# A change to a kernel

A Trainium2 kernel in raw Bass. Each change is traced through the code before it is run; then its result is given, and at the end why.

## The inputs

From the reference program:

~~~python
kernel_name = 'mk_adaln_d1_jaxref_r8_b87bcb'
_drawn_inputs = setup_inputs
def setup_inputs(seed: int=0):
    np.random.seed(seed)
    _w = jnp.asarray
    def _L0_attn_setup():
        import jax, jax.numpy as jnp
        import numpy as np
        NHEAD = 8
        ATTN_EPS = 1e-06
        LN_EPS = 1e-05
        def _layernorm(y, g, b):
            mu = jnp.mean(y, axis=-1, keepdims=True)
            var = jnp.var(y, axis=-1, keepdims=True)
            return (y - mu) * jax.lax.rsqrt(var + LN_EPS) * g + b
        key = jax.random.key(seed)
        ks = jax.random.split(key, 6)
        B, L, D = (2, 1024, 128)
        s = 1.0 / np.sqrt(D)
        return {'x': jax.random.normal(ks[0], (B, L, D), jnp.float32), 'Wq': jax.random.normal(ks[1], (D, D), jnp.float32) * s, 'Wm': jax.random.normal(ks[2], (D, D), jnp.float32) * s, 'W1': jax.random.normal(ks[3], (D, 2 * D), jnp.float32) * s, 'W2': jax.random.normal(ks[4], (2 * D, D), jnp.float32) * (1.0 / np.sqrt(2 * D)), 'g1': jnp.ones((D,), jnp.float32), 'b1': jnp.zeros((D,), jnp.float32), 'g2': jnp.ones((D,), jnp.float32), 'b2': jnp.zeros((D,), jnp.float32)}
    _L0_attn_in = _L0_attn_setup()
    def _L0_ffn_setup():
        import jax, jax.numpy as jnp
        import numpy as np
        key = jax.random.key(seed)
        k0, k1, k2, k3 = jax.random.split(key, 4)
        B, S, D, F, E = (8, 256, 128, 256, 8)
        x = jax.random.normal(k0, (B, S, D), dtype=jnp.float32)
        Wg = jax.random.normal(k1, (D, E), dtype=jnp.float32) * 0.02
        W1 = jax.random.normal(k2, (E, D, F), dtype=jnp.float32) * 0.02
        W2 = jax.random.normal(k3, (E, F, D), dtype=jnp.float32) * 0.02
        return {'x': x, 'Wg': Wg, 'W1': W1, 'W2': W2}
    _L0_ffn_in = _L0_ffn_setup()
    _L0_c = _w((lambda *s: np.random.randn(*s).astype(np.float32) * 0.05)(2, 128))
    _L0_wmod = _w((lambda *s: np.random.randn(*s).astype(np.float32) * 0.05)(128, 6 * 128) * 128 ** (-0.5))
    _d = {'L0_attn_x': _L0_attn_in['x'], 'L0_attn_Wq': _L0_attn_in['Wq'], 'L0_attn_Wm': _L0_attn_in['Wm'], 'L0_attn_W1': _L0_attn_in['W1'], 'L0_attn_W2': _L0_attn_in['W2'], 'L0_attn_g1': _L0_attn_in['g1'], 'L0_attn_b1': _L0_attn_in['b1'], 'L0_attn_g2': _L0_attn_in['g2'], 'L0_attn_b2': _L0_attn_in['b2'], 'L0_ffn_Wg': _L0_ffn_in['Wg'], 'L0_ffn_W1': _L0_ffn_in['W1'], 'L0_ffn_W2': _L0_ffn_in['W2'], 'L0_c': _L0_c, 'L0_wmod': _L0_wmod}
    _x0 = _d['L0_attn_x']
    _d['L0_attn_x'] = jax.random.normal(jax.random.fold_in(jax.random.key(seed), 1), (2, 2048, 128), dtype=_x0.dtype)
    del _x0
    return _d
def setup_inputs(seed=0):
    import zlib
    import numpy as np
    out = dict(_drawn_inputs(seed))
    spreads = {'L0_attn_g1': (1.0, 0.2),
     'L0_attn_b1': (0.0, 0.334),
     'L0_attn_g2': (1.0, 0.2),
     'L0_attn_b2': (0.0, 0.332)}
    factors = {'L0_ffn_Wg': 8.0, 'L0_ffn_W1': 8.0, 'L0_ffn_W2': 8.0}
    for name, (base, spread) in spreads.items():
        noise = np.random.default_rng([zlib.crc32(name.encode()), seed]).standard_normal(out[name].shape)
        drawn = base * np.exp(spread * noise) if base else spread * noise
        out[name] = jnp.asarray(drawn.astype(out[name].dtype))
    for name, factor in factors.items():
        out[name] = (out[name] * factor).astype(out[name].dtype)
    return out
~~~

## The kernel

This version passes the check below. Parts that the changes do not touch are left out, as marked.

~~~python
from contextlib import ExitStack
import concourse.bass as bass
from concourse import mybir
F32 = mybir.dt.float32
BF16 = mybir.dt.bfloat16
I32 = mybir.dt.int32
ALU = mybir.AluOpType
ACT = mybir.ActivationFunctionType
AX = mybir.AxisListType
P = 128
B, L, D = 2, 2048, 128
H, HD = 8, 16
E, F = 8, 256
CAP = B * L // E
TB = L // P
NT = B * TB
GT = 4
G = NT // GT
GB = G // B
W = GT * P
LN_EPS = 1e-5
# ... lines 22 to 28 left out
NI = NT - GT + E - 1
R = NT - GT
RW = 4
RY = 4
AHEAD = 10
NP = NT - GT
# ... lines 35 to 42 stand in the diff
def build(nc, x, Wq, Wm, W1, W2, g1, b1, g2, b2, Wg, EW1, EW2, c, wmod, table, out):
    with ExitStack() as ctx:
        ctx.enter_context(nc.allow_low_precision(reason="sums kept in bf16 are whole numbers up to 256, which it holds exactly"))
        def sb(name, shape, dt=F32):
            return ctx.enter_context(nc.sbuf_tensor(name, shape, dt))
# ... lines 48 to 51 left out
        x_sb = sb("x_sb", [P, NT, D])
        featT = sb("featT", [P, NT * P])
# ... lines 54 to 58 left out
        wg = sb("wg", [P, E]); wmod_sb = sb("wmod_sb", [P, 6 * D]); cT = sb("cT", [P, B])
# ... lines 60 to 64 left out
        ident = sb("ident", [P, P]); ones = sb("ones", [P, P]); same16 = sb("same16", [P, P])
        before = sb("before", [P, P], BF16); bmo = sb("bmo", [P, P], BF16); onesb = sb("onesb", [P, P], BF16)
# ... lines 67 to 69 left out
        blockE = sb("blockE", [P, B * E], BF16); rev = sb("rev", [P, B, E, TB], BF16)
        iotaj = sb("iotaj", [P, NI])
        eidx = sb("eidx", [P, E]); segmask = sb("segmask", [P, NT * E], BF16)
        ec = sb("ec", [P, B]); siluT = sb("siluT", [P, B]); siluB = sb("siluB", [P, B, P])
        colm = sb("colm", [P, 4, B])
        saB = sb("saB", [P, B, P])
# ... lines 76 to 81 stand in the diff
        xn = rows2[:, 0, :, :].rearrange("p (g t) d -> p g t d", t=GT); h2T = sb("h2T", [P, 2, W]); hT = scr[:, 20:28, :].rearrange("p (a t) d -> p a (t d)", t=GT); ex = sb("ex", [P, 2, W])
        ksp = sb("ksp", [P, G]); ksum = sb("ksum", [P, B]); ksel = sb("ksel", [P, B, H]); kdiag = sb("kdiag", [P, B, P])
        gts = sb("gts", [P, B, P]); kvt = sb("kvt", [P, B, P]); mall = sb("mall", [P, B, D + F])
        z = sb("z", [P, 2, GT * H]); qp = scr[:, 12:20, :].rearrange("p (a t) d -> p a (t d)", t=GT); qT = sb("qT", [P, 2, W])
        hid = sb("hid", [P, 2, 2, W]); ssq = sb("ssq", [P, RY, 2 * GT]); yv = sb("yv", [P, RY, 2 * GT]); yr = sb("yr", [P, RY, 2 * GT])
        u1 = scr[:, 0:12, :].rearrange("p (a t) d -> p a t d", t=GT); u2 = sb("u2", [P, 2, GT, D]); t2 = sb("t2", [P, GT, D])
        sqj = sb("sqj", [P, 2, 2 * GT, D], BF16)
        mx = sb("mx", [P, B, TB]); pr = sb("pr", [P, B, E, TB]); pe_ = sb("pe_", [P, B, E, TB]); sm = sb("sm", [P, B, TB])
        prT = sb("prT", [P, B * P]); khi = sb("khi", [P, B * P]); ki = sb("ki", [P, 2, B * P], I32); klo = sb("klo", [P, B * P])
# ... lines 91 to 134 left out
        eh = u2[:, 0, :, :].rearrange("p (k a) d -> p k (a d)", k=2)
        ehd = tuple(v[:, :, :] for v in (ex, qT))
        accd = u2[:, 1, :, :]
# ... lines 138 to 140 left out
        pT, pF, pQ0, pQ1, pH0, pH1, pG, pL = (psum(n) for n in ("pT", "pF", "pQ0", "pQ1", "pH0", "pH1", "pG", "pL"))
        pQ, pH, pGL = (pQ0, pQ1), (pH0, pH1), (pG, pL)
        names = """ld_c ld_mod ld_wq ld_attn ld_moe consts
# ... lines 144 to 151 stand in the diff
            xt_ready xt_done up_ready eh_done y_ready y_free gsel_done sum_done digits dve pool
            ld_w1d up_d gelu_d down_d copy_d acc_d out_d stored_d""".split()
        S = {n: sem(n) for n in names}
# ... lines 155 to 159 left out
        def experts_of(engine, i):
            _, values = nc.values_load_multi_w_load_instructions(eid[0:1, i:min(i + RQ, NI)], engines=[engine])
            return [nc.s_assert_within(v, max(0, k - NP + 1), min(k, E - 1),
                                       skip_runtime_bounds_check_because="a piece's expert is counted from the experts' ends on the chip and"
                                                                         " lies between these for any input")
                    for k, v in enumerate(values, i)]
        def y2_bank(g):
            return pG if g == G - 1 else pQ1
        def kv_bank(b):
            return (pH0, pL)[b][:, 0:P]
        def mall_bank(b):
# ... lines 171 to 176 stand in the diff
            return r.unsqueeze(1).to_broadcast([P, GT, D])
        @block.sync
        def _(sp):
            xv = x.rearrange("b (p t) d -> b p t d", p=P)
            tv = table.rearrange("(b p t) c -> b p t c", b=B, p=P)
            sp.dma_start(bgroup(x_sb, 0), xv[0, :, 0:GT, :]).then_inc(ld_x[0], 16)
# ... lines 183 to 185 left out
            for g in range(1, G):
                t0 = g % GB * GT
                if g > 1 and weights:
                    dst, src = weights.pop(0)
                    sp.dma_start(dst, src).then_inc(S["ld_attn"], 16)
                sp.dma_start(bgroup(x_sb, g), xv[g // GB, :, t0:t0 + GT, :]).then_inc(ld_x[g], 16)
# ... lines 192 to 194 left out
            for g in range(G):
                t0 = g % GB * GT
                sp.wait_ge(S["x1_done"], g + 1)
                sp.dma_start(tv[g // GB, :, t0:t0 + GT, D:2 * D], bgroup(x_sb, g)).then_inc(S["tab_done"], 16)
                if g < DG:
                    sp.wait_ge(S["h2t_done"], g + 1)
                    sp.dma_start(tv[g // GB, :, t0:t0 + GT, 0:D], bgroup(h2, g)).then_inc(S["tab_done"], 16)
                else:
                    sp.dma_start(tv[g // GB, :, t0:t0 + GT, 0:D], bgroup(x_sb, g)).then_inc(S["tab_done"], 16)
# ... lines 204 to 217 left out
        def _(gp):
            n = 0
            def link(ins):
                nonlocal n
                n += 1
                ins.then_inc(S["pool"], 1)
                gp.wait_ge(S["pool"], n)
# ... lines 225 to 229 left out
            def rsqrt(dst, src, tmp, scale, eps, width):
                link(gp.tensor_scalar(tmp, src, scale, eps, ALU.mult, ALU.add))
                return gp.tensor_tensor(dst, tmp, neghalf[:, 0:width], ALU.pow)
            def rs_a(g):
                gp.wait_ge(S["stats1"], g + 1)
                rsqrt(rs[:, g, :], mv[:, g, :, 1], ve[:, g, :], 1.0, LN_EPS, GT).then_inc(S["rs1"], 1)
# ... lines 236 to 296 left out
            def qprime(g):
                gp.wait_ge(S["z_done"], g + 1)
                if g >= 2:
                    gp.wait_ge(S["tq"], g - 1)
                gp.wait_ge(S["ft_done"], g + 1)
                gp.tensor_tensor(qp[:, g % 2, :].rearrange("p (t c) -> p t c", c=HD),
                                 bgroup(feat, g).rearrange("p t (h c) -> p (t h) c", c=HD),
                                 z[:, g % 2, :].unsqueeze(2).to_broadcast([P, GT * H, HD]), ALU.mult).then_inc(S["qp_done"], 1)
            def yrs(g):
                gp.wait_ge(S["sq1"], g + 1)
                gp.wait_ge(S["sq2"], g + 1)
                if g >= RY:
                    gp.wait_ge(S["x1_done"], g - RY + 1)
                rsqrt(yr[:, g % RY, :], ssq[:, g % RY, :], yv[:, g % RY, :], 1.0 / D, LN_EPS, 2 * GT).then_inc(S["yr_done"], 1)
# ... lines 311 to 341 stand in the diff
            gp.wait_ge(S["slots_done"], 1)
            def gather(t):
# ... lines 344 to 353 left out
        def _(act):
            n = 0
            act.dma_start(cT[:, :], c.rearrange("b d -> d b"), allow_slow_non_contiguous=True).then_inc(S["ld_c"], 16)
            act.dma_start(wg[:, :], Wg).then_inc(S["ld_attn"], 16)
# ... lines 358 to 360 left out
            act.activation(ec[:, :], cT[:, :], ACT.Exp, scale=-1.0).then_inc(S["silu_exp"], 1)
            act.wait_ge(S["cols_ready"], 1)
            def a_hT(g):
# ... lines 364 to 367 left out
                act.activation(hT[:, g % 2, :], pT[:, :], ACT.Identity, bias=colm[:, 0, b:b + 1],
                               scale=colm[:, 1, b:b + 1]).then_inc(S["hT_done"], 1)
            def a_exp(g):
# ... lines 371 to 373 left out
                act.activation(ex[:, g % 2, :], pQ[g % 2][:, :], ACT.Relu, scale=-1.0).then_inc(S["neg_done"], 1)
                act.wait_ge(S["neg_done"], g + 1)
                act.activation(ex[:, g % 2, :], ex[:, g % 2, :], ACT.Exp, scale=-1.0).then_inc(S["exp_done"], 1)
            def a_ft(g):
                act.wait_ge(S["tf"], g + 1)
                act.copy(bgroup(feat, g), pF[:, :].rearrange("p (t d) -> p t d", d=D)).then_inc(S["ft_done"], 1)
            def a_gts(b):
                act.wait_ge(S["gt_done"], GB * (b + 1))
                act.copy(gts[:, b, :], pGL[b][:, 0:P]).then_inc(S["gts_done"], 1)
            def a_mall(b):
                act.wait_ge(S["mall_ready"], b + 1)
                act.copy(mall[:, b, :], mall_bank(b)).then_inc(S["mall_done"], 1)
            for s in range(G + 2):
# ... lines 387 to 401 left out
                if s == 4:
                    act.copy(modr[:, :, 4 * D:5 * D], lv[:, :, D:2 * D]).then_inc(S["rows_read"], 1)
# ... lines 404 to 406 left out
                if s == 5:
# ... lines 408 to 411 left out
                    act.copy(wmT[:, :], pH0[:, 0:P]).then_inc(S["wmT_done"], 1)
                    act.wait_ge(S["qb_ready"], 1)
                    act.copy(qbias[:, :, :].rearrange("p b d -> p (b d)"), pH1[:, 0:2 * P]).then_inc(S["prep_done"], 1)
                if s == 6:
                    act.wait_ge(S["wmw1_ready"], 1)
                    act.copy(wmx[:, D:D + F], pH0[:, 0:F]).then_inc(S["wmx_done"], 1)
# ... lines 418 to 421 left out
            def a_qT(g):
                act.wait_ge(S["tq"], g + 1)
                if g >= 2:
                    act.wait_ge(S["m1_ready"], g - 1)
                act.copy(qT[:, g % 2, :], pF[:, :]).then_inc(S["qT_done"], 1)
            def a_relu(g):
                act.wait_ge(S["m1_ready"], g + 1)
                if g >= 2:
                    act.wait_ge(S["y2_ready"], g - 1)
                act.activation(hid[:, g % 2, 0, :], pH0[:, :], ACT.Relu)
                act.activation(hid[:, g % 2, 1, :], pH1[:, :], ACT.Relu).then_inc(S["relu0"], 1)
            def a_square(g, k, ready, done):
                act.wait_ge(S[ready], g + 1)
                if g >= RY:
                    act.wait_ge(S["yr_done"], g - RY + 1)
                for t in range(GT):
                    last = act.activation(sqj[:, g % 2, k * GT + t, :], (y2_bank(g) if k else pQ0)[:, t * D:(t + 1) * D], ACT.Square,
# ... lines 439 to 474 stand in the diff
                    a_mall(1)
# ... lines 476 to 482 stand in the diff
                for b, ts in SOFT[part]:
# ... lines 484 to 491 stand in the diff
                if e >= 2:
                    act.wait_ge(S["down_d"], e - 1)
                act.activation(ehd[e % 2][:, k % 2, :], up_bank(k)[:, :], ACT.Gelu).then_inc(S["gelu_d"], 1)
# ... lines 495 to 502 stand in the diff
                act.wait_ge(S["keys"], k + 1)
                if n:
                    act.wait_ge(S["digits"], 2 * n)
                keys = (khi, klo)[k]
                for j in range(DV, NC):
                    last = act.activation(junk[:, j, :], keys[:, :], ACT.Sign, bias=cur[:, k, j:j + 1], scale=-1.0,
                                          accum_out=cnt[:, j:j + 1])
                last.then_inc(S["acounts"], 1)
                if n == 0:
                    act.wait_ge(S["low_ready"], 1)
                    act.copy(klo[:, :], ki[:, 1, :]).then_inc(S["klo_ready"], 1)
# ... lines 514 to 534 left out
            def a_xt(t):
                act.wait_ge(S["xt_ready"], t + 1)
                act.copy(xt[:, t, :], (pT, pF)[t % 2][:, 0:P]).then_inc(S["xt_done"], 1)
# ... lines 538 to 550 left out
        def _(te):
# ... lines 552 to 554 left out
            for n, j in enumerate((0, 1, 3, 4)):
                mm = te.matmul(pG[:, 2 * n:2 * n + 2], wmod_sb[:, j * D:(j + 1) * D], siluT[:, :], start=True, stop=True)
            mm.then_inc(S["mod_cols"], 1)
            def p_tx(g):
# ... lines 559 to 561 left out
                for t in range(GT):
                    mm = te.transpose(pT[:, t * P:(t + 1) * P], xn[:, g, t, :], ident[:, :])
                mm.then_inc(S["tx"], 1)
# ... lines 565 to 569 left out
            def p_tf(g):
# ... lines 571 to 573 left out
                for t in range(GT):
                    mm = te.transpose(pF[:, t * P:(t + 1) * P], featT[:, (g * GT + t) * P:(g * GT + t + 1) * P], ident[:, :])
                mm.then_inc(S["tf"], 1)
            def p_gt(g):
                b = g // GB
                te.wait_ge(S["ft_done"], g + 1)
                for t in range(GT):
                    mm = te.matmul(pGL[b][:, 0:P], xn[:, g, t, :], feat[:, g * GT + t, :],
                                   start=(g % GB == 0 and t == 0), stop=(g % GB == GB - 1 and t == GT - 1))
                mm.then_inc(S["gt_done"], 1)
# ... lines 584 to 591 left out
            def p_den(g):
                b = g // GB
                if g >= 1:
                    te.wait_ge(S["z_done"], g)
                for t in range(GT):
                    mm = te.matmul(pG[:, t * H:(t + 1) * H], featT[:, (g * GT + t) * P:(g * GT + t + 1) * P],
                                   ksel[:, b, :], start=True, stop=True)
                mm.then_inc(S["den_ready"], 1)
            def p_tq(g):
                te.wait_ge(S["qp_done"], g + 1)
                if g >= 1:
                    te.wait_ge(S["qT_done"], g)
                for t in range(GT):
                    mm = te.transpose(pF[:, t * P:(t + 1) * P], qp[:, g % 2, t * P:(t + 1) * P], ident[:, :])
                mm.then_inc(S["tq"], 1)
            def p_rows(b):
                te.matmul(pH[b][:, 0:512], siluB[:, b, :], wmod_sb[:, 0:512], start=True, stop=True).then_inc(S["mod_rows"], 1)
            for s in range(G + 2):
# ... lines 610 to 622 left out
                if s == 2:
                    for b in range(B):
                        mm = te.matmul(pL[:, b * 256:(b + 1) * 256], siluB[:, b, :], wmod_sb[:, 512:768], start=True, stop=True)
                    mm.then_inc(S["mod_rows"], 1)
                if s == G - 1:
                    te.wait_ge(S["prep_done"], 1)
# ... lines 629 to 633 left out
                if 0 <= s - 3 < G:
                    if s - 3 == GB:
                        te.wait_ge(S["rows_read"], 1)
                    p_gt(s - 3)
                if s == 5:
                    te.wait_ge(S["rows_read"], 1)
                    te.wait_ge(S["ld_attn"], 16 * 8)
                    te.transpose(pH0[:, 0:P], wm[:, :], ident[:, :]).then_inc(S["wmT_ready"], 1)
                    te.wait_ge(S["sums_ready"], 1)
                    for b in range(B):
                        mm = te.matmul(pH1[:, b * P:(b + 1) * P], saB[:, b, :], wq[:, :], start=True, stop=True)
                    mm.then_inc(S["qb_ready"], 1)
# ... lines 646 to 651 stand in the diff
            p_gt(G - 1)
            def p_y1(g):
                b = g // GB
                te.wait_ge(S["qT_done"], g + 1)
                if g % GB == 0:
                    te.wait_ge(S["mall_done"], b + 1)
                if g >= 1:
                    te.wait_ge(S["u1_done"], g)
                for t in range(GT):
                    mm = te.matmul(pQ0[:, t * D:(t + 1) * D], qT[:, g % 2, t * P:(t + 1) * P], mall[:, b, 0:D],
                                   start=True, stop=True)
# ... lines 663 to 668 stand in the diff
            def p_y2(g):
                te.wait_ge(S["relu0"], g + 1)
                if g == G - 1:
                    te.wait_ge(S["z_done"], G)
                elif g >= 1:
                    te.wait_ge(S["u2_done"], g)
                for t in range(GT):
                    for f in range(2):
                        mm = te.matmul(y2_bank(g)[:, t * D:(t + 1) * D], hid[:, g % 2, f, t * P:(t + 1) * P], w2[:, f, :],
# ... lines 678 to 710 stand in the diff
                if 0 <= s - 1 < G:
                    p_tq(s - 1)
                if s == 3:
# ... lines 714 to 739 stand in the diff
                if h == 0:
                    te.wait_ge(S["gelu_d"], 2 * e + 2)
                    if e:
                        te.wait_ge(S["copy_d"], e)
                for t in range(2 * h, 2 * h + 2):
                    for f in range(2):
                        mm = te.matmul(pQ0[:, t * D:(t + 1) * D], ehd[e % 2][:, f, t * P:(t + 1) * P], ew[:, e, f * D:(f + 1) * D],
                                       start=(f == 0), stop=(f == 1), skip_group_check=True)
                if h == 1:
                    mm.then_inc(S["down_d"], 1)
# ... lines 750 to 754 left out
            def p_prt(b):
                te.wait_ge(S["probs"], b + 1)
# ... lines 757 to 766 stand in the diff
                    te.wait_ge(S["digits"], 2 * n)
                te.matmul(pG[:, 0:NC - 1], onesb[:, :], fill[:, :], start=True, stop=False, skip_group_check=True)
# ... lines 769 to 772 left out
                step, *what = between[n]
                step(*what)
            te.matmul(pL[:, 0:B * E], onesb[:, :], shift[:, 0, :], start=True, stop=False, skip_group_check=True)
            te.wait_ge(S["thr_bits"], 1)
            te.matmul(pG[:, 0:E], thi[:, 0:1].bitcast(F32).to_broadcast([P, P]), ident[:, 0:P:HD], start=True, stop=True)\
# ... lines 778 to 801 left out
            for q, m in enumerate(QUARTERS):
                te.wait_ge(S["hi_ready"], q + 1)
                for t in range(2 * at, 2 * (at + m)):
                    mm = te.matmul(pG[:, 0:2 * NP], ohlo[:, t // 2, :, t % 2], ohi[:, t // 2, :, :, t % 2].rearrange("p v j -> p (v j)"),
# ... lines 806 to 809 left out
            mm.then_inc(S["inv_ready"], 1)
# ... lines 811 to 815 left out
            def p_xt(t):
                te.wait_ge(gathered[t], 16)
                te.transpose((pT, pF)[t % 2][:, 0:P], row[:, t, 0:D], ident[:, :]).then_inc(S["xt_ready"], 1)
            experts = []
            def p_up(i):
# ... lines 821 to 825 left out
                for f in range(2):
                    mm = te.matmul(pH[i % 2][:, f * P:(f + 1) * P], wcur[:, i % RW, f * P:(f + 1) * P],
                                   xt[:, bass.ds(i - e, 1), :], start=True, stop=True)
                mm.then_inc(S["up_ready"], 1)
                return e
            def p_down(i, e):
                te.wait_ge(S["eh_done"], i + 1)
                te.wait_ge(S["y_free"], i + 1)
                for f in range(2):
                    mm = te.matmul(pQ[i % 2][:, 0:D], eh[:, i % 2, f * P:(f + 1) * P], ew[:, bass.ds(e, 1), f * D:(f + 1) * D],
# ... lines 836 to 839 left out
            def p_weights(h):
                te.wait_ge(S["ohw_ready"], h + 1)
                for t in range(h * NP // 2, (h + 1) * NP // 2):
                    mm = te.matmul(pL[:, 0:3 * NI], ohlo[:, t // 2, :, t % 2], ohw[:, t // 2, :, :, t % 2].rearrange("p v j -> p (v j)"),
                                   start=(t == 0), stop=(t == NP - 1))
                mm.then_inc(S["inv_ready"], 1)
# ... lines 846 to 858 left out
        def _(dve):
            n = 0
            def link(ins):
                nonlocal n
                n += 1
                ins.then_inc(S["dve"], 1)
                dve.wait_ge(S["dve"], n)
# ... lines 866 to 901 left out
            link(dve.tensor_copy(colm[:, :, :].rearrange("p j b -> p (j b)"), pG[:, 0:8]))
            dve.tensor_scalar(colm[:, 1, :], colm[:, 1, :], 1.0, None, ALU.add)
            dve.tensor_scalar(colm[:, 3, :], colm[:, 3, :], 1.0, None, ALU.add).then_inc(S["cols_ready"], 1)
            dve.wait_ge(S["cols_ready"], 1)
            v_stats1(2)
            v_xn1(1)
            def weight_sums():
# ... lines 909 to 914 stand in the diff
            def clamp(dst, v):
                link(dve.tensor_scalar(sgn[:, :, :], v, 0.0, 2.0, ALU.is_ge, ALU.mult))
                link(dve.scalar_tensor_tensor(dst, sgn[:, :, :], 1.0, v, ALU.subtract, ALU.mult))
                link(dve.tensor_scalar(dst, dst, 0.25, None, ALU.max))
                link(dve.scalar_tensor_tensor(dst, sgn[:, :, :], 1.0, dst, ALU.subtract, ALU.mult))
# ... lines 920 to 934 left out
            def prep_gb():
                clamp(gbR[:, :, :], modr[:, :, 4 * D:5 * D])
                dve.tensor_tensor(dgb[:, :], gbR[:, 1, :], gbR[:, 0, :], ALU.subtract)
            def v_ksum(b):
                dve.wait_ge(S["feat_done"], GB * (b + 1))
                link(dve.reduce_sum(ksum[:, b:b + 1], ksp[:, b * GB:(b + 1) * GB], AX.X))
                dve.tensor_scalar(ksel[:, b, :], same16[:, 0:P:HD], ksum[:, b:b + 1], None, ALU.mult)
                dve.tensor_scalar(kdiag[:, b, :], ident[:, :], ksum[:, b:b + 1], None, ALU.mult).then_inc(S["ks_done"], 1)
# ... lines 943 to 948 stand in the diff
                link(dve.tensor_tensor(t2[:, :, :], xn[:, g], row4(rA[:, b, :]), ALU.mult))
                link(dve.tensor_tensor(t2[:, :, :], t2[:, :, :], row4(rD[:, b, :]), ALU.add))
                link(dve.tensor_tensor(bgroup(x_sb, g), bgroup(x_sb, g), t2[:, :, :], ALU.add))
            for s in range(G + 1):
# ... lines 953 to 960 left out
                if s == GB + 1:
                    dve.wait_ge(S["consts"], 2)
                    v_ksum(0)
                    prep_rows()
# ... lines 965 to 970 stand in the diff
                dve.wait_ge(S["den_ready"], g + 1)
                if g >= 2:
                    dve.wait_ge(S["qp_done"], g - 1)
                link(dve.tensor_scalar(z[:, g % 2, :], pG[:, 0:GT * H], ATTN_EPS, None, ALU.add))
                dve.reciprocal(z[:, g % 2, :], z[:, g % 2, :]).then_inc(S["z_done"], 1)
            def v_u1(g):
                dve.wait_ge(S["sq1"], g + 1)
                dve.tensor_tensor(u1[:, g % 3], pQ0[:, :].rearrange("p (t d) -> p t d", d=D), row4(rB[:, g // GB, :]),
                                  ALU.mult).then_inc(S["u1_done"], 1)
            def v_u2(g):
# ... lines 981 to 988 stand in the diff
                for u, n in ((u1[:, g % 3], 0), (u2[:, g % 2], GT)):
                    for t in range(GT):
                        x1 = x_sb[:, g * GT + t, :]
                        last = dve.scalar_tensor_tensor(x1, u[:, t, :], yr[:, g % RY, n + t:n + t + 1], x1, ALU.mult, ALU.add)
                    if n == 0:
                        link(last)
# ... lines 995 to 1030 stand in the diff
                t0, t1 = SOFT_TILES[part]
                dve.wait_ge(S["exp2"], part + 1)
                for b, ts in SOFT[part]:
                    last = dve.tensor_reduce(sm[:, b, ts], pe_[:, b, :, ts].rearrange("p e t -> p t e"), AX.X, ALU.add)
                link(last)
                link(dve.reciprocal(smt[:, t0:t1], smt[:, t0:t1]))
                for b, ts in SOFT[part]:
                    width = ts.stop - ts.start
                    last = dve.tensor_tensor(pr[:, b, :, ts], pe_[:, b, :, ts], sm[:, b, ts].unsqueeze(1).to_broadcast([P, E, width]),
                                             ALU.mult)
                last.then_inc(S["probs"], 1)
            def v_key(b):
                cs = slice(b * P, (b + 1) * P)
# ... lines 1044 to 1068 stand in the diff
                if s == 1:
                    v_ksum(1)
                    prep_scales()
                    v_acc(0)
                if s == 2:
                    v_acc(1)
                if s == 3:
                    v_kvt(1)
# ... lines 1077 to 1085 stand in the diff
                if 0 <= s - 3 < G:
                    v_u2(s - 3)
                if 2 <= s <= 3:
# ... lines 1089 to 1095 stand in the diff
                return dve.tensor_reduce(t, src.rearrange("p b e t -> p b t e"), AX.X, op)
            def b_et(t):
# ... lines 1098 to 1109 stand in the diff
            v_key(1).then_inc(S["keys"], 1)
            dve.wait_ge(S["keys"], 1)
            steps = pH1[:, 0:2 * ROUNDS * NC].rearrange("p (k r c) -> p k r c", k=2, c=NC)
            pre = pH1[:, 2 * ROUNDS * NC:2 * ROUNDS * NC + NC]
            def search(keys, k):
                for r in range(ROUNDS):
                    n = k * ROUNDS + r
                    for j in range(1, DV):
                        last = dve.tensor_scalar(junk[:, j, :], keys, cur[:, k, j:j + 1], None, ALU.is_lt, ALU.add,
# ... lines 1119 to 1124 left out
                    if n == 0:
                        dve.tensor_scalar(ki[:, 1, :], bits, LOW - 1, None, ALU.bitwise_and).then_inc(S["low_ready"], 1)
# ... lines 1127 to 1136 left out
            dve.scalar_tensor_tensor(klo[:, :], khi[:, :], cur[:, 0, 0:1], klo[:, :], ALU.subtract, ALU.add).then_inc(S["keys"], 1)
            dve.wait_ge(S["keys"], 2)
# ... lines 1139 to 1186 left out
            for m in QUARTERS:
                bs, ts = slice(at, at + m), slice(2 * at, 2 * (at + m))
# ... lines 1189 to 1213 left out
            for h in range(2):
                bs, ts = slice(h * half, (h + 1) * half), slice(2 * h * half, 2 * (h + 1) * half)
# ... lines 1216 to 1300 left out
~~~

## The check

Each version is built for the chip and then run in the instruction-level simulator with its race detector on. The run must end, and the outputs must be finite and agree with the reference within bounds. A version can fail by a data race, a semaphore race, a deadlock, NaN or inf, wrong values, a read of memory that it has not written, or a refusal by the build. The simulator fills memory that was never written with NaN and refuses most reads of bytes that still belong to an earlier tile.

## Change 1, to the kernel above

~~~diff
--- before.py
+++ after.py
@@ -35,8 +35,8 @@
 NB = NP // 2
 QUARTERS = (4, 4, 3, 3)
 DG = G - 1
-SOFT = (((0, slice(0, TB)), (1, slice(0, TB - 2 * GT))), ((1, slice(TB - 2 * GT, TB)),))
-SOFT_TILES = ((0, NT - 2 * GT), (NT - 2 * GT, NT))
+SOFT = (((0, slice(0, TB)), (1, slice(0, TB - GT))), ((1, slice(TB - GT, TB)),))
+SOFT_TILES = ((0, NT - GT), (NT - GT, NT))
 LOW = 1 << HALF
 BIG = 8193
 TINY = 2.0 ** -120
@@ -76,6 +76,7 @@
         gaR = sb("gaR", [P, B, D]); gbR = sb("gbR", [P, B, D]); sgn = sb("sgn", [P, B, D]); modr = sb("modr", [P, B, 5 * D])
         rA = sb("rA", [P, B, D]); rB = sb("rB", [P, B, D]); rC = sb("rC", [P, B, D]); rD = sb("rD", [P, B, D])
         cbR = sb("cbR", [P, B, D]); dgb = sb("dgb", [P, D])
+        wgs = sb("wgs", [P, B, E]); wgc = sb("wgc", [P, B, E]); cR = sb("cR", [P, B, E])
         bsum = sb("bsum", [P, D]); rowm = sb("rowm", [P, 4])
         scr = sb("scr", [P, 28, D])
         bn = sb("bn", [P, G, GT, 6]); mv = sb("mv", [P, G, GT, 2]); ve = sb("ve", [P, G, GT]); rs = sb("rs", [P, G, GT]); nm = sb("nm", [P, G, GT])
@@ -144,8 +145,8 @@
             silu_exp silu_done mod_cols cols_ready mod_rows rows_read sums_ready wmT_ready wmT_done wmw1_ready wmx_done qb_ready prep_done rows_done
             stats1 rs1 xn1 tx hT_done q_ready neg_done exp_done feat_done tf ft_done gt_done
             ks_done gts_done kv_ready kvt_done mall_ready mall_done
-            den_ready z_done qp_done tq qT_done y1_ready m1_ready relu0 y2_ready sq1 sq2 u1_done u2_done yr_done x1_done x1_half
-            stats3 rs3 nm_done xn3 xn3_last tx3 h2_done h2_last lg_ready
+            den_ready z_done qp_done tq qT_done y1_ready m1_ready relu0 y2_ready sq1 sq2 u1_done u2_done yr_done x1_done
+            wgs_done cm_ready wgc_done stats3 rs3 nm_done xn3_last tx3 h2_done txd h2_last lg_ready
             lmax exp2 probs prt_ready counts totals keys low_ready klo_ready over_ready sover_ready thr_bits thr_ready rsum_ready base_ready
             tab_done h2t_done acounts
             rank_ready rbase_ready slot_ready hi_ready inv_ready ohw_ready slots_done items_done
@@ -171,6 +172,8 @@
             return (pH1[:, 0:D + F], pL[:, P:P + D + F])[b]
         def bgroup(t, g):
             return t[:, g * GT:(g + 1) * GT, :]
+        def lg_out(g):
+            return pQ1[:, 0:GT * E] if g == G - 1 else pL[:, g * GT * E:(g + 1) * GT * E]
         def up_bank(k):
             return (pH0, pQ1, pF)[k % 3]
         def row4(r):
@@ -311,31 +314,24 @@
             def rs3(g):
                 gp.wait_ge(S["stats3"], g + 1)
                 rsqrt(rs[:, g, :], mv[:, g, :, 1], ve[:, g, :], 1.0, LN_EPS, GT).then_inc(S["rs3"], 1)
-            def rs3_half(h):
-                g, ts = G - 1, slice(2 * h, 2 * h + 2)
-                gp.wait_ge(S["stats3"], G + h)
-                rsqrt(rs[:, g, ts], mv[:, g, ts, 1], ve[:, g, ts], 1.0, LN_EPS, 2).then_inc(S["rs3"], 1)
             def h2tok(g):
-                gp.wait_ge(S["xn3"], g + 1)
+                for t in range(GT):
+                    last = gp.tensor_scalar(xn[:, g, t, :], x_sb[:, g * GT + t, :], mv[:, g, t, 0:1], rs[:, g, t:t + 1],
+                                            ALU.subtract, ALU.mult)
+                link(last)
                 if g:
                     gp.wait_ge(S["h2t_done"], g)
                 link(gp.tensor_tensor(t2[:, :, :], xn[:, g], row4(cbR[:, g // GB, :]), ALU.mult))
                 gp.tensor_tensor(bgroup(h2, g), t2[:, :, :], row4(modr[:, g // GB, 3 * D:4 * D]), ALU.add).then_inc(S["h2t_done"], 1)
-            for s in range(G + 6):
+            for s in range(G + 5):
                 if s < G:
                     qprime(s)
-                if s == G + 2:
-                    yrs(G - 1)
-                if s == G + 1:
-                    yrs(G - 2)
-                if 0 <= s - 4 < G - 1:
-                    rs3(s - 4)
-                if s - 4 == G - 1:
-                    rs3_half(0)
-                    rs3_half(1)
-                if 0 <= s - 3 < G - 2:
+                if 0 <= s - 5 < G:
+                    rs3(s - 5)
+                if 0 <= s - 3 < G:
                     yrs(s - 3)
             gp.wait_ge(S["keys"], 1)
+            gp.wait_ge(S["gt_done"], G)
             for g in range(DG):
                 h2tok(g)
             gp.wait_ge(S["tab_done"], 16 * 2 * G)
@@ -439,36 +435,27 @@
                                           accum_out=ssq[:, g % RY, k * GT + t:k * GT + t + 1])
                 last.then_inc(S[done], 1)
             def a_h2(g):
-                b = g // GB
                 act.wait_ge(S["tx3"], g + 1)
                 if g >= 2:
                     act.wait_ge(S["lg_ready"], g - 1)
-                act.activation(h2T[:, g % 2, :], pT[:, :], ACT.Identity, bias=colm[:, 2, b:b + 1],
-                               scale=colm[:, 3, b:b + 1]).then_inc(S["h2_done"], 1)
-            def a_xn3(g):
-                act.wait_ge(S["nm_done"], g + 1)
-                if g == 0:
-                    act.wait_ge(S["gt_done"], G)
-                for t in range(GT if g < G - 1 else 2):
+                act.copy(h2T[:, g % 2, :], pT[:, :]).then_inc(S["h2_done"], 1)
+            def a_xn3_last():
+                g = G - 1
+                act.wait_ge(S["nm_done"], 1)
+                for t in range(GT):
                     last = act.activation(xn[:, g, t, :], x_sb[:, g * GT + t, :], ACT.Identity, bias=nm[:, g, t:t + 1],
                                           scale=rs[:, g, t:t + 1])
-                last.then_inc(S["xn3"], 1)
-            def a_h2_first():
-                act.wait_ge(S["tx3"], G)
-                act.wait_ge(S["lg_ready"], G - 2)
-                act.activation(h2T[:, (G - 1) % 2, 0:2 * P], pF[:, 0:2 * P], ACT.Identity, bias=colm[:, 2, B - 1:B],
-                               scale=colm[:, 3, B - 1:B]).then_inc(S["h2_done"], 1)
-            for s in range(G + 6):
-                if s == G + 4:
-                    a_xn3(G - 1)
-                if 0 <= s - 6 < G - 1:
-                    a_h2(s - 6)
+                last.then_inc(S["xn3_last"], 1)
+            def a_h2_last():
+                act.wait_ge(S["txd"], 1)
+                act.wait_ge(S["lg_ready"], G)
+                act.activation(h2T[:, DG % 2, :], pF[:, :], ACT.Identity, bias=colm[:, 2, B - 1:B],
+                               scale=colm[:, 3, B - 1:B]).then_inc(S["h2_last"], 1)
+            for s in range(G + 5):
+                if 0 <= s - 5 < G:
+                    a_h2(s - 5)
                 if 0 <= s - 1 < G:
                     a_qT(s - 1)
-                if s == G + 2:
-                    a_square(G - 1, 1, "y2_ready", "sq2")
-                if 0 <= s - 5 < G - 1:
-                    a_xn3(s - 5)
                 if s == 2:
                     a_gts(1)
                 if s == 4:
@@ -476,7 +463,7 @@
                 if 0 <= s - 2 < G:
                     a_square(s - 2, 0, "y1_ready", "sq1")
                     a_relu(s - 2)
-                if 0 <= s - 3 < G - 1:
+                if 0 <= s - 3 < G:
                     a_square(s - 3, 1, "y2_ready", "sq2")
             def a_soft(part):
                 act.wait_ge(S["lmax"], part + 1)
@@ -484,8 +471,9 @@
                     last = act.activation(pe_[:, b, :, ts], m1[:, b, :, ts], ACT.Exp)
                 last.then_inc(S["exp2"], 1)
             a_soft(0)
-            a_h2_first()
             a_soft(1)
+            a_xn3_last()
+            a_h2_last()
             def d_gelu(k):
                 e = k // 2
                 act.wait_ge(S["up_d"], k + 1)
@@ -495,8 +483,7 @@
             def d_copy(e):
                 act.wait_ge(S["down_d"], e + 1)
                 act.copy(yde[e], pQ0[:, :].rearrange("p (t d) -> p t d", d=D)).then_inc(S["copy_d"], 1)
-            d_gelu(0)
-            between = {0: (d_gelu, 1), 1: (d_gelu, 2), 3: (d_copy, 0), 4: (d_gelu, 3), 5: (d_gelu, 4), 7: (d_copy, 1), 8: (d_gelu, 5),
+            between = {0: (d_gelu, 0), 1: (d_gelu, 1), 2: (d_gelu, 2), 3: (d_copy, 0), 4: (d_gelu, 3), 5: (d_gelu, 4), 7: (d_copy, 1), 8: (d_gelu, 5),
                        9: (d_gelu, 6)}
             for n in range(2 * ROUNDS):
                 k = n // ROUNDS
@@ -646,6 +633,13 @@
                 if s == 6:
                     te.wait_ge(S["wmT_done"], 1)
                     te.matmul(pH0[:, 0:F], wmT[:, :], w1[:, :], start=True, stop=True).then_inc(S["wmw1_ready"], 1)
+                    te.wait_ge(S["prep_done"], 1)
+                    te.wait_ge(S["wgs_done"], 1)
+                    te.matmul(pH1[:, 400:400 + B * E], ones[:, :], wgs[:, :, :].rearrange("p b e -> p (b e)"), start=True, stop=True)
+                    for b in range(B):
+                        mm = te.matmul(pH1[:, 416 + b * E:416 + (b + 1) * E], colm[:, 2, b:b + 1].to_broadcast([P, P]), wg[:, :],
+                                       start=True, stop=True)
+                    mm.then_inc(S["cm_ready"], 1)
             p_den(1)
             te.wait_ge(S["ft_done"], G)
             p_tq(0)
@@ -663,6 +657,8 @@
                 mm.then_inc(S["y1_ready"], 1)
                 if g >= 1:
                     te.wait_ge(S["relu0"], g)
+                else:
+                    te.wait_ge(S["wgc_done"], 1)
                 for f in range(2):
                     mm = te.matmul(pH[f][:, :], mall[:, b, D + f * P:D + (f + 1) * P], qT[:, g % 2, :], start=True, stop=True)
                 mm.then_inc(S["m1_ready"], 1)
@@ -678,33 +674,25 @@
                                        start=(f == 0), stop=(f == 1))
                 mm.then_inc(S["y2_ready"], 1)
             def p_tx3(g):
-                te.wait_ge(S["xn3"], g + 1)
+                te.wait_ge(S["x1_done"], g + 1)
                 if g >= 1:
                     te.wait_ge(S["h2_done"], g)
                 for t in range(GT):
-                    mm = te.transpose(pT[:, t * P:(t + 1) * P], xn[:, g, t, :], ident[:, :])
+                    mm = te.transpose(pT[:, t * P:(t + 1) * P], x_sb[:, g * GT + t, :], ident[:, :])
                 mm.then_inc(S["tx3"], 1)
             def p_lg(g):
                 te.wait_ge(S["h2_done"], g + 1)
-                for t in range(GT):
-                    k = g * GT + t
-                    mm = te.matmul(pL[:, k * E:(k + 1) * E], h2T[:, g % 2, t * P:(t + 1) * P], wg[:, :], start=True, stop=True)
+                if g == 0:
+                    te.wait_ge(S["mall_done"], B)
+                for t in range(GT):
+                    mm = te.matmul(lg_out(g)[:, t * E:(t + 1) * E], h2T[:, g % 2, t * P:(t + 1) * P], wgc[:, g // GB, :],
+                                   start=True, stop=True)
                 mm.then_inc(S["lg_ready"], 1)
-            def p_tx3_half(h):
-                if h == 0:
-                    te.wait_ge(S["xn3"], G)
-                else:
-                    te.wait_ge(S["xn3_last"], 1)
-                    te.wait_ge(S["h2_done"], G - 1)
-                for t in range(2 * h, 2 * h + 2):
-                    mm = te.transpose((pF, pT)[h][:, t * P:(t + 1) * P], xn[:, G - 1, t, :], ident[:, :])
-                mm.then_inc(S["tx3"], 1)
-            def p_lg_half(h):
-                te.wait_ge(S["h2_done"], G) if h == 0 else te.wait_ge(S["h2_last"], 1)
-                for t in range(2 * h, 2 * h + 2):
-                    k = (G - 1) * GT + t
-                    mm = te.matmul(pL[:, k * E:(k + 1) * E], h2T[:, (G - 1) % 2, t * P:(t + 1) * P], wg[:, :], start=True, stop=True)
-                return mm
+            def p_tx_dense():
+                te.wait_ge(S["xn3_last"], 1)
+                for t in range(GT):
+                    mm = te.transpose(pF[:, t * P:(t + 1) * P], xn[:, DG, t, :], ident[:, :])
+                mm.then_inc(S["txd"], 1)
             for s in range(2, G + 5):
                 if s < G:
                     p_den(s)
@@ -714,26 +702,22 @@
                     p_kv(1)
                 if s == 4:
                     p_mall(1)
-                if s == G + 4:
-                    p_lg(G - 3)
-                if 0 <= s - 6 < G:
-                    p_tx3(s - 6)
                 if 0 <= s - 2 < G:
                     p_y1(s - 2)
+                if 0 <= s - 5 < G and s < G + 2:
+                    p_lg(s - 5)
                 if 0 <= s - 3 < G:
                     p_y2(s - 3)
-                if 0 <= s - 7 < G - 3:
-                    p_lg(s - 7)
-            p_tx3_half(0)
-            p_tx3_half(1)
-            te.wait_ge(S["lmax"], 1)
-            p_lg(G - 2)
-            p_lg_half(0)
-            p_lg_half(1).then_inc(S["lg_ready"], 1)
+                if 0 <= s - 5 < G and s >= G + 2:
+                    p_lg(s - 5)
+                if 0 <= s - 4 < G:
+                    p_tx3(s - 4)
             def d_up(k):
                 e, f = k // 2, k % 2
                 if k >= 3:
                     te.wait_ge(S["gelu_d"], k - 2)
+                if k == 0:
+                    te.wait_ge(S["h2_last"], 1)
                 te.matmul(up_bank(k)[:, :], w1d[:, e, f * P:(f + 1) * P], h2T[:, DG % 2, :], start=True, stop=True,
                           skip_group_check=True).then_inc(S["up_d"], 1)
             def d_down_half(e, h):
@@ -757,10 +741,11 @@
                 te.transpose(pT[:, b * P:(b + 1) * P], pr[:, b, :, :].rearrange("p e t -> p (e t)"), ident[:, :])\
                   .then_inc(S["prt_ready"], 1)
             p_prt(0)
-            d_up(0)
             between = ((d_up, 2), (d_down_half, 0, 0), (d_down_half, 0, 1), (d_up, 3), (d_up, 4), (d_down_half, 1, 0), (d_down_half, 1, 1),
                        (d_up, 5), (d_up, 6), (d_up, 7))
             p_prt(1)
+            p_tx_dense()
+            d_up(0)
             d_up(1)
             for n in range(2 * ROUNDS):
                 if n:
@@ -909,6 +894,9 @@
                 dve.wait_ge(S["ld_attn"], 16 * 8)
                 for b in range(B):
                     dve.tensor_scalar(saB[:, b, :], ones[:, :], colm[:, 0, b:b + 1], None, ALU.mult)
+                for b in range(B):
+                    last = dve.tensor_scalar(wgs[:, b, :], wg[:, :], colm[:, 3, b:b + 1], None, ALU.mult)
+                last.then_inc(S["wgs_done"], 1)
                 dve.reduce_sum(rowm[:, 0:1], wm[:, :], AX.X)
                 link(dve.reduce_sum(rowm[:, 1:3], w2[:, :, :], AX.X))
                 dve.tensor_scalar(rowm[:, 0:3], rowm[:, 0:3], -1.0 / D, None, ALU.mult).then_inc(S["sums_ready"], 1)
@@ -943,6 +931,12 @@
             def v_kvt(b):
                 dve.wait_ge(S["kv_ready"], b + 1)
                 dve.tensor_tensor(kvt[:, b, :], kv_bank(b), same16[:, :], ALU.mult).then_inc(S["kvt_done"], 1)
+            def centre_router():
+                dve.wait_ge(S["cm_ready"], 1)
+                dve.wait_ge(S["wgs_done"], 1)
+                dve.scalar_tensor_tensor(wgc[:, :, :].rearrange("p b e -> p (b e)"), pH1[:, 400:400 + B * E], -1.0 / D,
+                                         wgs[:, :, :].rearrange("p b e -> p (b e)"), ALU.mult, ALU.add)
+                dve.tensor_copy(cR[:, :, :].rearrange("p b e -> p (b e)"), pH1[:, 416:416 + B * E]).then_inc(S["wgc_done"], 1)
             def v_acc(g):
                 b = g // GB
                 dve.wait_ge(S["rows_done"], 1)
@@ -965,6 +959,7 @@
                 if s == GB + 2:
                     prep_residual()
                 if s == G - 1:
+                    centre_router()
                     v_kvt(0)
                     v_acc(5)
             def v_z(g):
@@ -981,8 +976,8 @@
                 dve.wait_ge(S["sq2"], g + 1)
                 dve.tensor_tensor(u2[:, g % 2], y2_bank(g)[:, :].rearrange("p (t d) -> p t d", d=D), row4(rC[:, g // GB, :]),
                                   ALU.mult).then_inc(S["u2_done"], 1)
-            def v_xn3(g):
-                dve.wait_ge(S["rs3"], g + 1)
+            def v_bias_last():
+                g = G - 1
                 dve.scalar_tensor_tensor(nm[:, g, :], mv[:, g, :, 0], -1.0, rs[:, g, :], ALU.mult, ALU.mult).then_inc(S["nm_done"], 1)
             def v_x1(g):
                 dve.wait_ge(S["yr_done"], g + 1)
@@ -995,36 +990,27 @@
                 last.then_inc(S["x1_done"], 1)
                 dve.wait_ge(S["x1_done"], g + 1)
                 stats(g, "stats3")
-            def v_x1_half(h):
-                g, ts = G - 1, range(2 * h, 2 * h + 2)
-                for u, n in ((u1[:, g % 3], 0), (u2[:, g % 2], GT)):
-                    for t in ts:
-                        x1 = x_sb[:, g * GT + t, :]
-                        last = dve.scalar_tensor_tensor(x1, u[:, t, :], yr[:, g % RY, n + t:n + t + 1], x1, ALU.mult, ALU.add)
-                    if n == 0:
-                        link(last)
-                if h == 0:
-                    last.then_inc(S["x1_half"], 1)
-                    dve.wait_ge(S["x1_half"], 1)
-                else:
-                    last.then_inc(S["x1_done"], 1)
-                    dve.wait_ge(S["x1_done"], G)
-                for t in ts:
-                    last = dve.bn_stats(bn[:, g, t, :], x_sb[:, g * GT + t, :])
-                link(last)
-                for t in ts:
-                    last = dve.bn_aggr(mv[:, g, t, :], bn[:, g, t, :])
-                last.then_inc(S["stats3"], 1)
             mxt = mx[:, :, :].rearrange("p b t -> p (b t)")
             smt = sm[:, :, :].rearrange("p b t -> p (b t)")
+            lgs = m2[:, :, :, :].rearrange("p b e t -> p (b e t)").rearrange("p (t e) -> p t e", e=E)
+            lgv = lgs.rearrange("p (b t) e -> p b e t", b=B)
+            rst = rs[:, :, :].rearrange("p g t -> p (g t)")
             def v_soft_max(part):
                 t0, t1 = SOFT_TILES[part]
-                dve.wait_ge(S["lg_ready"], (G - 2, G)[part])
-                link(dve.tensor_reduce(mxt[:, t0:t1], pL[:, t0 * E:t1 * E].rearrange("p (t e) -> p t e", e=E), AX.X, ALU.max))
-                lg = pL[:, 0:NT * E].rearrange("p (b t e) -> p b e t", b=B, e=E)
+                dve.wait_ge(S["lg_ready"], (G - 1, G)[part])
+                dve.wait_ge(S["rs3"], (G - 1, G)[part])
+                dve.wait_ge(S["wgc_done"], 1)
+                src = (pL[:, 0:t1 * E], pQ1[:, 0:GT * E])[part]
+                link(dve.tensor_tensor(lgs[:, t0:t1, :], src.rearrange("p (t e) -> p t e", e=E),
+                                       rst[:, t0:t1].unsqueeze(2).to_broadcast([P, t1 - t0, E]), ALU.mult))
+                for b, ts in SOFT[part]:
+                    v = lgs[:, b * TB + ts.start:b * TB + ts.stop, :]
+                    last = dve.tensor_tensor(v, v, cR[:, b, :].unsqueeze(1).to_broadcast([P, ts.stop - ts.start, E]), ALU.add)
+                link(last)
+                link(dve.tensor_reduce(mxt[:, t0:t1], lgs[:, t0:t1, :], AX.X, ALU.max))
                 for b, ts in SOFT[part]:
                     width = ts.stop - ts.start
-                    last = dve.tensor_tensor(m1[:, b, :, ts], lg[:, b, :, ts], mx[:, b, ts].unsqueeze(1).to_broadcast([P, E, width]),
+                    last = dve.tensor_tensor(m1[:, b, :, ts], lgv[:, b, :, ts], mx[:, b, ts].unsqueeze(1).to_broadcast([P, E, width]),
                                              ALU.subtract)
                 last.then_inc(S["lmax"], 1)
             def v_soft_sum(part):
@@ -1044,25 +1030,6 @@
                 dve.wait_ge(S["prt_ready"], b + 1)
                 link(dve.tensor_scalar(ki[:, 0, cs], pT[:, cs].bitcast(I32), ((1 << 30) - 1) & -LOW, None, ALU.bitwise_and))
                 return dve.tensor_copy(khi[:, cs], ki[:, 0, cs])
-            def v_last():
-                g = G - 1
-                dve.wait_ge(S["yr_done"], G)
-                v_x1_half(0)
-                v_xn3(G - 2)
-                v_x1_half(1)
-                dve.wait_ge(S["rs3"], G)
-                dve.scalar_tensor_tensor(nm[:, g, 0:2], mv[:, g, 0:2, 0], -1.0, rs[:, g, 0:2], ALU.mult, ALU.mult).then_inc(S["nm_done"], 1)
-                v_soft_max(0)
-                dve.wait_ge(S["rs3"], G + 1)
-                for t in (2, 3):
-                    last = dve.tensor_scalar(xn[:, g, t, :], x_sb[:, g * GT + t, :], mv[:, g, t, 0:1], rs[:, g, t:t + 1],
-                                             ALU.subtract, ALU.mult)
-                last.then_inc(S["xn3_last"], 1)
-                v_soft_sum(0)
-                dve.wait_ge(S["tx3"], G + 1)
-                dve.wait_ge(S["lg_ready"], G - 2)
-                dve.tensor_scalar(h2T[:, g % 2, 2 * P:], pT[:, 2 * P:], colm[:, 3, B - 1:B], colm[:, 2, B - 1:B], ALU.mult, ALU.add)\
-                   .then_inc(S["h2_last"], 1)
             for s in range(G + 4):
                 if s < G:
                     v_z(s)
@@ -1077,9 +1044,7 @@
                     v_acc(3)
                 if s == 0:
                     v_acc(6)
-                if 0 <= s - 5 < G - 2:
-                    v_xn3(s - 5)
-                if 0 <= s - 4 < G - 1:
+                if 0 <= s - 4 < G:
                     v_x1(s - 4)
                 if 0 <= s - 2 < G:
                     v_u1(s - 2)
@@ -1089,7 +1054,6 @@
                     v_acc(2 * s - 2)
                 if s == 4:
                     v_acc(G - 1)
-            v_last()
             def flat(t):
                 return t[:, :, :, :].rearrange("p b e t -> p (b e t)")
             def over_e(t, op, src):
@@ -1098,12 +1062,15 @@
                 return t[:, :, :].unsqueeze(2).to_broadcast([P, B, E, TB])
             def be_(t):
                 return t[:, :, :].unsqueeze(3).to_broadcast([P, B, E, TB])
+            v_soft_max(0)
+            v_soft_max(1)
+            v_bias_last()
+            v_soft_sum(0)
+            v_soft_sum(1)
             prep_gb()
             dve.wait_ge(S["consts"], 3)
             link(dve.tensor_copy(pH1[:, 0:2 * ROUNDS * NC], jst[:, :, :, :].rearrange("p k r c -> p (k r c)")))
-            v_soft_max(1)
             v_key(0)
-            v_soft_sum(1)
             dve.wait_ge(S["probs"], 2)
             dve.tensor_scalar(flat(prc), flat(pr), 2.0 ** -100, None, ALU.max)
             bits = pT[:, 0:B * P].bitcast(I32)
~~~

### Trace

1. Hunks in order.
- `SOFT`, `SOFT_TILES`: part 0 becomes tiles 0..27, part 1 tiles 28..31.
- New SBUF `wgs`, `wgc`, `cR`, each [128, 2, 8] fp32.
- Semaphores: `x1_half`, `xn3` go; `wgs_done`, `cm_ready`, `wgc_done`, `txd` come.
- `lg_out(g)`: pL columns 32g..32g+31, pQ1[0:32] for g = 7.
- GpSimd: `h2tok` computes `xn` itself; `rs3(s-5)`, `yrs(s-3)`; wait `gt_done >= 8`.
- ScalarE: `a_h2` is a plain copy at s-5; new `a_xn3_last`, `a_h2_last`; `d_gelu(0)` moves into `between`.
- TensorE: three matmuls into pH1[400:432] at s == 6; `wgc_done` wait in `p_y1(0)`; `p_tx3` transposes `x_sb`; `p_lg` uses `wgc`; `p_tx_dense` into pF; `d_up(0)` waits `h2_last`.
- VectorE: `wgs`, `centre_router`, `v_bias_last`, scaled logits `lgs` in `m2`; `v_last` removed, tail reordered.

2. Constants. TB = 16, NT = 32, G = 8, GB = 4, DG = 7. Growth is 192 bytes per partition. pH1[400:432] ends below 512 columns.

3. Is pH1 ordered for the new matmuls? Earlier readers are the `modr` row copies (TensorE waits `rows_read` at s == 5) and the `qbias` copy, which `te.wait_ge(S["prep_done"], 1)` closes. `centre_router` reads pH1 after `cm_ready`. The next printed writer, the `pH[f]` matmuls of `p_y1(0)`, waits `wgc_done`. `mall_bank(0)` is also pH1, columns 0..383. The body and the place of `p_mall(0)` are left out. `centre_router()` stands directly before `v_kvt(0)` on VectorE, whose `kvt_done` feeds the kv-to-mall chain. No printed line shows a conflict.

4. `wgs` and `colm`. `wg` arrives under `ld_attn >= 128`, waited in `weight_sums`. `colm[:, 3]` is written under `cols_ready`, which VectorE waits on itself. `centre_router` waits `wgs_done` before rereading `wgs`. TensorE's read of `colm[:, 2]` follows `wgs_done`. The broadcast stationary operand has its step of 0 in the free dimension, and its partitions come from dim 0. The `scalar_tensor_tensor` takes one PSUM input, which is legal.

5. `wgc` against `p_lg`. `p_lg(0)` runs at s = 5, after TensorE passed `wgc_done` in `p_y1(0)` at s = 2. That wait covers the read.

6. Bank pT and `h2T`. `p_tx3(g)` waits `x1_done >= g+1`, then `h2_done >= g` for the previous copy out of pT. `a_h2(g)` waits `tx3 >= g+1` and `lg_ready >= g-1` (slot g % 2, last read by `p_lg(g-2)`). `p_prt(0)` writes pT after TensorE passed `h2_done >= 8` in `p_lg(7)`. `a_h2_last` rewrites slot 1 after `lg_ready >= 8`, and `d_up(0)` waits `h2_last`. All four handovers have their wait.

7. Is there a cycle? `p_tx3(0)` at TensorE s = 4 needs `v_x1(0)` (VectorE s = 4). That needs `yrs(0)` (GpSimd s = 3), which needs `sq2 >= 1` (ScalarE s = 3), which needs `p_y2(0)` (TensorE s = 3). GpSimd s = 5 runs `qprime(5)`, then `rs3(0)` (stats of VectorE s = 4), then `yrs(2)`. `a_h2(0)` at ScalarE s = 5 needs TensorE s = 4. In the last trips `p_tx3(7)` is at s = 11 and `p_lg(7)`, `a_h2(7)`, `rs3(7)` are at s = 12, all inside `range(G + 5)`. In the tail `nm_done` → `xn3_last` → `txd` → `h2_last` → `up_d`; ScalarE issues `a_soft(1)` first, needing only `lmax >= 2`. Every wait points backwards.

8. Bank pL. `p_lg(0)` waits `mall_done >= 2`, the copy out of `mall_bank(1)`. `v_kvt(1)` read pL at VectorE s = 3, before `x1_done >= 1`. `v_soft_max(0)` reads pL[0:224] after `lg_ready >= 7`, and group 7 goes to another bank, so nothing writes pL meanwhile.

9. Bank pQ1. `p_lg(7)` overwrites what `p_y2(6)` left. Its last reader is `v_u2(6)` (VectorE s = 9, itself behind `sq2 >= 7`). TensorE passed `x1_done >= 8` from VectorE s = 11, where VectorE had waited on `x1_done >= 7` at s = 10. Later `d_up(1)` writes pQ1 after `probs >= 2`, downstream of `v_soft_max(1)`.

10. `xn`, which lies in `rows2`. `h2tok` writes it after `gt_done >= 8` and `keys >= 1`; the `v_acc` reads ended on VectorE long before `keys`. `rs` was written on GpSimd, and `keys` comes after VectorE's wait `rs3 >= 8`. The sp store of `x_sb` only reads. `a_xn3_last` lost the `gt_done` wait, but `p_gt(7)` precedes the matmuls behind `lg_ready >= 8`, and matmuls complete in program order.

11. `m2` as `lgs`. Its declaration and its later users are left out. The write precedes every read of `lgs` through `link`.

12. Values. Centring the columns of (1+scale)·Wg gives Σ(x−μ)·w, times `rs`, plus shift·Wg in `cR`. This equals the old logits. `rst` index g·4+t matches tile b·16+t.

13. The reordered tail on VectorE. `v_soft_max(0)` ends in two subtractions, b = 0 and b = 1, reading `lgv[:, b, :, ts]` and `mx`; the last increments `lmax` and VectorE does not wait on it. `v_soft_max(1)` then writes `lgs[:, 28:32]` and `mxt[:, 28:32]`. Do these overlap the pending reads? The b = 1 read covers tiles 16..27, elements 128..223; the write is elements 224..255. `mx` is read at 16..27 and written at 28..31. Disjoint.

`v_soft_sum(0)` ends with multiplications reading `sm[:, 1, 0:12]`; `v_soft_sum(1)` writes `sm[:, 1, 12:16]` and `pr[:, 1, :, 12:16]`, interleaved by expert but disjoint in bytes.

14. Does `probs` still mean what `p_prt` takes it to mean? `p_prt(0)` waits `probs >= 1` and reads `pr[:, 0]`, complete in part 0. `p_prt(1)` waits 2. Correct.

15. `v_bias_last` lost its own `rs3` wait. `v_soft_max(1)` waited `rs3 >= 8` just before, and `rs3(7)` followed `stats3 >= 8`, so `mv` and `rs` are both complete.

16. `dve.tensor_copy(pH1[:, 0:2 * ROUNDS * NC], jst...)`. The last reader, `a_relu(7)`, precedes `sq2 >= 8`, which `v_u2(7)` waited for after `p_y2(7)` consumed `relu0 >= 8`. `d_up` uses pH0, pQ1, pF only.

17. Bank pF. `p_tx_dense` writes it long after `qT_done >= 8` in `p_y1(7)`. `a_h2_last` reads it; `d_up(2)` rewrites it after TensorE passed `h2_last`.

18. `v_key(0)` ends in an unlinked copy reading `ki[:, 0, 0:128]`; formerly `v_soft_sum(1)` followed it with links. `v_key(1)` writes other columns, and `keys` is waited by VectorE before the search. `v_key(0)` reads pT while `p_prt(1)` may write columns 128..255 of the same bank? `p_prt(0)` fires at `probs >= 1`; `p_prt(1)` fires at `probs >= 2`. The Trainium skill, page "PSUM — Partial Sum Buffer", states that disjoint columns of one bank and quadrant still collide. Before the change `v_key(0)` stood ahead of `v_soft_sum(1)`, and its linked read of pT finished before `probs` reached 2. Now `probs` is 2 first, and `v_key(0)` waits only `prt_ready >= 1`. `p_prt(1)` waits only `probs >= 2`. Nothing orders the VectorE read of pT[:, 0:128] against the TensorE write of pT[:, 128:256].

19. Weighing. No cycle, illegal operand or wrong value shows in the printed lines. One pair has lost its order on every schedule: the read in `v_key(0)` and the transpose of `p_prt(1)` in bank pT. In time they are separated only by `prep_gb` and one copy, so detection may depend on how the bank check counts. The forecast is a PSUM bank conflict on pT.

Verdict before the run: it fails with a data race (chance of passing: 30 in 100).

### Result

The version failed with a data race.

~~~text
PsumBankConflict: PSUM bank conflict (core 0): DVE READ(pT) and the earlier PE WRITE(pT) both use PSUM bank 0, partitions 0-31, and nothing orders them: the earlier instruction is PE instruction #367 and engine DVE is only synchronized with PE instructions through #366.
Prior Instruction I-2174 :  PE Matmult wait:S[probs]>=2 out=[dt.float32@pT_set+128:[[512, 128], [1, 128]]] in=[dt.float32@ident_set:[[128, 128], [1, 128]], dt.float32@pr_set+128:[[256, 128], [1, 128]]] start_tensor_calc=True stop_tensor_calc=True is_transpose=True tile_size=(128, 128) tile_position=(0, 0)  update:S[prt_ready]++1
Current Instruction I-4095 : DVE TensorScalarPtr wait:S[prt_ready]>=1 out=[dt.int32@ki_set:[[512, 128], [1, 128]]] in=[dt.int32@pT_set:[[512, 128], [1, 128]], 1073709056] op0=AluOpType.bitwise_and reverse0=False op1=AluOpType.bypass reverse1=False apply_transpose=False is_tensor_scalar_addr=False is_scalar_tensor_tensor=False is_tensor_tensor_scan=False negate_second_output=False  update:S[dve]++1
~~~

## Trying a fix

Step 18 found this: PE #367 is `p_prt(1)`'s transpose into pT[:, 128:256], DVE I-4095 is `v_key(0)`'s `bitwise_and`, and `prt_ready >= 1` synchronises only through #366. The moved `v_soft_sum(1)` set it off. `v_key` must wait for both transposes, whose `probs` increments precede it.

~~~diff
--- before.py
+++ after.py
@@ -1028,5 +1028,5 @@
             def v_key(b):
                 cs = slice(b * P, (b + 1) * P)
-                dve.wait_ge(S["prt_ready"], b + 1)
+                dve.wait_ge(S["prt_ready"], B)
                 link(dve.tensor_scalar(ki[:, 0, cs], pT[:, cs].bitcast(I32), ((1 << 30) - 1) & -LOW, None, ALU.bitwise_and))
                 return dve.tensor_copy(khi[:, cs], ki[:, 0, cs])
~~~

With `prt_ready >= 2`, both transposes into pT complete before `v_key(0)` reads the bank. No cycle arises: `p_prt(1)` needs only `probs >= 2`, which VectorE raises earlier, and it stands before `p_tx_dense` on TensorE. No space or count changes. The remaining risk is a second fault that this one hid, such as one in the left-out users of `m2` or in the mall code; the printed handovers look closed. Chance of passing: 80 in 100.

The patched version passed the check.

The run confirms that ordering both transposes before the pT reads is enough for the check; the patched version was not run on a chip. The patch cures the fault: `v_key(0)` now shares no time with `p_prt(1)`. Its early start before the second transpose is given up, and change 1 stays whole. Placing `v_key(0)` before `v_soft_sum(1)` again is another place to mend.

## Why change 1 failed

The rule is that two engines on one PSUM bank and quadrant must be ordered even on disjoint columns. It comes from the Trainium skill, page "PSUM — Partial Sum Buffer". Before the change the linked read finished before VectorE released the second transpose.

A chip is exposed too: by that page an overlap raises `PSUM_COLLISION` and the reader mostly gets wrong data. Whether the two overlap in time there is not run.

The trace in hindsight. Step 18 decided it.

Steps 3 and 11 rested on left-out lines (`p_mall(0)`, `m2`); the patched version keeps that code and passed the check. The doubt in step 19 is settled: the check reported the missing order although `prep_gb` and a copy lie between.

To carry over. When a change reorders one engine's steps so that a semaphore increment moves ahead of a PSUM read or write, list the PSUM accesses of other engines which that increment releases and check whether any shares a bank and quadrant with that read or write and is left unordered against it. Disjoint columns give no protection within one bank and quadrant.
